# A change to a kernel

A Trainium2 kernel in raw Bass. Each change is traced through the code before it is run; then its result is given, and at the end why.

## The inputs

The reference program's inputs, by name, type and shape:

~~~text
x: float32 [50000, 128]
src: int32 [25000]
dst: int32 [25000]
edge_attr_128: float32 [25000, 128]
edge_attr_16: float32 [25000, 16]
edge_attr_4: float32 [25000, 4]
edge_type_5: int32 [25000]
node_vec1: float32 [50000, 1]
L0_gnn_W: float32 [4, 128, 128]
L0_gnn_We: float32 [4, 128, 128]
L0_gnn_att_src: float32 [4, 128]
L0_gnn_att_dst: float32 [4, 128]
L0_gnn_att_edge: float32 [4, 128]
L0_gnn_bias: float32 [4, 128]
L0_gnn_ln_gamma: float32 [4, 128]
L0_gnn_ln_beta: float32 [4, 128]
L1_gnn_relvecs: float32 [3, 5, 128]
L1_gnn_lin_w: float32 [3, 128, 128]
L1_gnn_lin_b: float32 [3, 128]
L1_gnn_ln_w: float32 [3, 128]
L1_gnn_ln_b: float32 [3, 128]
L2_gnn_Ws0: float32 [128, 128]
L2_gnn_Wn0: float32 [128, 128]
L2_gnn_b0: float32 [128]
L2_gnn_Ws1: float32 [128, 128]
L2_gnn_Wn1: float32 [128, 128]
L2_gnn_b1: float32 [128]
L2_gnn_Ws2: float32 [128, 128]
L2_gnn_Wn2: float32 [128, 128]
L2_gnn_b2: float32 [128]
L3_gnn_W_sc0: float32 [32, 32]
L3_gnn_W_sc1: float32 [32, 32]
L3_gnn_W_l10: float32 [32, 32]
L3_gnn_W_l11: float32 [32, 32]
L3_gnn_W_mlp1: float32 [16, 64]
L3_gnn_W_mlp2: float32 [64, 128]
L3_gnn_W_l2a: float32 [32, 32]
L3_gnn_W_l2b: float32 [32, 32]
L3_gnn_W_l2c: float32 [32, 32]
L3_gnn_W_l2d: float32 [32, 32]
L3_gnn_A0: float32 [32, 1]
L3_gnn_A1: float32 [32, 1]
~~~

## The kernel

This version passes the check below. Parts that the changes do not touch are left out, as marked.

~~~python
from contextlib import ExitStack
import concourse.bass as bass
from concourse import mybir
F32 = mybir.dt.float32
U8 = mybir.dt.uint8
I32 = mybir.dt.int32
U32 = mybir.dt.uint32
ALU = mybir.AluOpType
ACT = mybir.ActivationFunctionType
AX_X = mybir.AxisListType.X
P = 128
D = 128
KT = 4
BLOCK = P * KT
# ... lines 15 to 19 left out
TW = 132
T0W = 136
ONE, AS, AD, MAP = 128, 129, 130, 132
XB, NA = T0W, T0W + D
REC = 32
R_DST, R_SRC, R_TYPE, R_SH, R_LEN, R_TE = 0, 1, 2, 4, 8, 24
# ... lines 26 to 32 stand in the diff
    def mark(self, ins):
        self.k += 1
        ins.then_inc(self.sem, 1)
        return self.k
    def need(self, k):
        self.eng.wait_ge(self.sem, self.base + k)
    def run(self, ins):
        self.need(self.mark(ins))
    def close(self):
        assert self.k <= self.per, self.k
        if self.k < self.per:
            self.eng.sem_inc(self.sem, self.per - self.k)
class Block:
    def __init__(self, n, i, m):
        self.n, self.i, self.m, self.s2, self.s4, self.t4 = n, i, m, m % 2, m % 4, i + m // 4
class Pass:
# ... lines 49 to 56 left out
    def sb(self, name, shape, dt=F32):
        return self.ctx.enter_context(self.nc.sbuf_tensor(f"{self.name}_{name}", shape, dt))
    def ps(self, name, banks=1):
        return self.ctx.enter_context(self.nc.psum_tensor(f"{self.name}_{name}", [P, 512] if banks == 1 else [P, banks, 512], F32))
    def sem(self, name):
        self.owned.append(self.nc.alloc_semaphore(f"{self.name}_{name}"))
        return self.owned[-1]
    def sems(self, name, n):
        return [self.sem(f"{name}{k}") for k in range(n)]
    def block(self):
        return self.ctx.enter_context(self.nc.Block())
def spread(ap, n):
    return ap.unsqueeze(1).to_broadcast([ap.shape[0], n, ap.shape[1]])
def fan(ap, n):
    return ap.unsqueeze(2).to_broadcast([ap.shape[0], ap.shape[1], n])
def backward(ap):
    (ps, pn), (fs, fn) = ap.ap
    return bass.AP(ap.tensor, ap.offset + fs * (fn - 1), [[ps, pn], [-fs, fn]])
def done(eng, sem, b, back=0):
    if not isinstance(b.n, int) or b.n >= back:
        eng.wait_ge(sem, b.n + (1 - back))
def landed(eng, sems, b, back=0, each=16):
    if not isinstance(b.n, int) or b.n >= back:
        eng.wait_ge(sems[b.s4], (b.t4 + (1 if back == 0 else 0)) * each)
# ... lines 81 to 85 left out
def times(eng, steps, n, loop=True):
# ... lines 87 to 104 left out
class Kernel:
# ... lines 106 to 108 left out
        self.G = C // KT
# ... lines 110 to 112 left out
        self.KG = self.G
        self.HALF = K // 2
        self.ND = K * P
        assert self.HALF <= P and K % 2 == 0 and self.NBLK % 2 == 0
    def dram(self, name, shape, dt=F32):
        return self.nc.dram_tensor(name, shape, dt, kind="Internal").ap()
    def dense_at(self, ap, n, f0=0, f1=None):
        v = ap[0:self.NP, f0:f1 if f1 else ap.shape[1]]
        return v.rearrange("(b p k) d -> b p k d", p=P, k=KT)[bass.ds(n, 1)].rearrange("b p k d -> (b p) k d")
    def slot_at(self, ap, base, n, f1=None):
        v = ap[base:base + self.ND, 0:f1 if f1 else ap.shape[1]]
        return v.rearrange("(b p k) d -> b p k d", p=P, k=KT)[bass.ds(n, 1)].rearrange("b p k d -> (b p) k d")
    def build(self):
        nc, C, K, NP, ND, HALF, KG = self.nc, self.C, self.K, self.NP, self.ND, self.HALF, self.KG
        self.rec_s = self.dram("records", (1 + ND + 1, REC))
        self.rec_d = self.rec_s[1:1 + ND]
        self.same_d = self.dram("same_as_before", (ND,), U8)
        self.ic_d = self.dram("slot_shares", (ND,))
        self.terms_d = self.dram("logit_terms_of_edges", (2, 4, P, K))
        self.t0w = self.dram("gat_rows0", (NP, 2 * T0W))
        self.t0 = self.t0w[:, 0:T0W]
        self.d0 = self.dram("gat_slots0", (ND, D))
        self.tab = [None] + [self.dram(f"gat_rows{l}", (NP + ND, TW)) for l in range(1, 4)]
# ... lines 136 to 142 stand in the diff
        self.hTs = [self.dram(f"sage_slots_t{l}", (KG, P, BLOCK)) for l in range(3)]
        self.based = self.dram("base_slots", (ND, D))
        self.f = self.dram("features", (NP + ND, D))
        with ExitStack() as ctx:
            def keep(name, shape, dt=F32):
                return ctx.enter_context(nc.sbuf_tensor(name, shape, dt))
# ... lines 149 to 161 left out
            with ExitStack() as gat:
# ... lines 163 to 170 left out
                self.Wg = gat.enter_context(nc.sbuf_tensor("Wg", [P, 4, TW], F32))
                self.cg = gat.enter_context(nc.sbuf_tensor("cg", [P, 4, TW], F32))
# ... lines 173 to 182 left out
                self.H = gat.enter_context(nc.sbuf_tensor("H", [P, K, T0W], F32))
                self.lt = gat.enter_context(nc.sbuf_tensor("logit_terms", [P, 2, K], F32))
                self.pw = gat.enter_context(nc.sbuf_tensor("pw", [P, K], F32))
                self.pl = gat.enter_context(nc.sbuf_tensor("pl", [P, K], F32))
                self.te2 = gat.enter_context(nc.sbuf_tensor("te2", [P, K], F32))
                first = 0
                for l in range(4):
# ... lines 190 to 192 left out
                        self.plain_rows(l, first, (self.NBLK - first) // (4 - l))
                        first += (self.NBLK - first) // (4 - l)
                    with ExitStack() as marks:
                        self.same = marks.enter_context(nc.sbuf_tensor(f"same_run{l}", [P, ND], U8))
                        self.soft(l)
# ... lines 198 to 204 stand in the diff
            for l in range(3):
                self.run(f"s{l}", lambda q: SageSlots(self, q, l))
            self.run("tp", lambda q: PathSlots(self, q))
    def plain_rows(self, l, lo, n):
        with Pass(self.nc, f"p{l}") as q:
# ... lines 210 to 215 left out
        block = q.block()
        @block.sync
        def _(sp):
            times(sp, [x for s in streams for x in s.sync(sp)], self.KG)
            for s in streams:
                s.stores_landed(sp)
        @block.gpsimd
        def _(pool):
            for s in streams:
                s.gpsimd(pool)
        @block.tensor
        def _(pe):
            times(pe, [x for s in streams for x in s.tensor(pe)], self.KG)
            for s in streams:
                s.last_tensor(pe)
        @block.scalar
        def _(act):
            times(act, [x for s in streams for x in s.scalar(act)], self.KG)
        @block.vector
        def _(v):
            times(v, [x for s in streams for x in s.vector(v)], self.KG)
            for s in streams:
                s.last_vector(v)
    def records(self):
        a, C, G, K, NP, rec_s, ident = self.a, self.C, self.G, self.K, self.NP, self.rec_s, self.ident
        ND = self.ND
        NJ = NP // P
        with Pass(self.nc, "rec") as q:
            rec = q.sb("rec", [P, C, REC])
# ... lines 245 to 257 left out
            wld, ld, eld = q.sem("weights_in"), q.sem("loaded"), q.sems("edges_in", 4)
            idr, wt, wtk, vm, vk = (q.sem(n) for n in ("ident_ready", "we_turned", "we_kept", "vte_made", "vte_kept"))
            tr, tk, dm, dk = (q.sem(n) for n in ("edges_turned", "edges_kept", "dots_made", "dots_kept"))
# ... lines 261 to 264 left out
            def _(sp):
# ... lines 266 to 271 left out
                def load(b):
                    done(sp, tr, b, 4)
                    sp.dma_start(ea[:, b.s4, :, :], e_v[bass.ds(b.n, 1)].rearrange("g p k d -> (g p) k d")).then_inc(eld[b.s4], 16)
# ... lines 275 to 293 left out
            def _(pool):
                pool.memset(ident[:, :], 0.0).then_inc(idr, 1)
                pool.wait_ge(idr, 1)
                pool.affine_select(out=ident[:, :], in_=ident[:, :], compare_op=ALU.not_equal, fill=1.0,
                                   base=0, pattern=[[-1, P]], channel_multiplier=1).then_inc(idr, 1)
# ... lines 299 to 304 left out
            def _(pe):
# ... lines 306 to 315 left out
                def turn(b):
                    landed(pe, eld, b)
                    done(pe, tk, b, 2)
                    for k in range(KT):
                        mm = pe.transpose(psE[b.s2][:, k * P:(k + 1) * P], ea[:, b.s4, k, :], ident[:, :])
                    mm.then_inc(tr, 1)
                def dots(b):
# ... lines 323 to 355 left out
    def order(self):
        a, C, G, ident, rec_d = self.a, self.C, self.G, self.ident, self.rec_d
        moved = self.dram("records_moved", (C * P, REC))
        with Pass(self.nc, "order") as q:
# ... lines 360 to 372 left out
            before = q.sb("before", [P, BLOCK])
            hit = q.sb("hit", [P, 2, BLOCK])
            got = q.sb("got", [P, 1])
            rec = q.sb("rec", [P, REC])
# ... lines 377 to 379 left out
            row_in, row_used, ch, ixr, rec_in, put, gate, mvd, num, vgate = (q.sem(n) for n in ("row_in", "row_used", "steps", "index_ready", "record_in",
# ... lines 381 to 419 left out
            def _(pe):
                pe.wait_ge(on, 1)
                pe.wait_ge(dr, 1)
                pe.matmul(pd[0:1, 0:1], drops[:, :], ones[:, :], start=True, stop=True).then_inc(dm, 1)
# ... lines 424 to 466 left out
    def graph(self):
        K, KG, HALF, ND, ident, rec_s = self.K, self.KG, self.HALF, self.ND, self.ident, self.rec_s
        RW = P + 2
# ... lines 470 to 472 left out
            before = q.sb("before", [HALF, 2, P], U8)
# ... lines 474 to 487 left out
            pr, pc = q.ps("rows", 4), q.ps("cols")
# ... lines 489 to 623 left out
        a, ident, Wg, cg = self.a, self.ident, self.Wg, self.cg
# ... lines 625 to 661 left out
            def _(act):
                act.wait_ge(tr, 1)
                act.activation(WT[:, :, :].rearrange("p l d -> p (l d)"), pt[:, :], ACT.Copy).then_inc(tk, 1)
# ... lines 665 to 689 left out
        a, K, NP, NBLK, ident = self.a, self.K, self.NP, self.NBLK, self.ident
# ... lines 691 to 699 left out
            tr, tk, mm_, om, xm, ir = (q.sem(n) for n in ("turned", "turned_kept", "product_made", "result_ready", "x_ready", "index_ready"))
# ... lines 701 to 704 left out
                def load(b):
                    landed(sp, xstored, b, 4)
                    sp.dma_start(x[:, b.s4, :, 0:D], self.dense_at(a["x"], b.n)).then_inc(xin[b.s4], 16)
                def store(b):
                    done(sp, om, b)
                    sp.sem_inc(gate, 1)
                    sp.dma_start(self.dense_at(self.t0w, b.n, 0, TW), res[:, b.s4]).then_inc(stored[b.s4], 16)
# ... lines 712 to 733 left out
                def turn(b):
                    landed(pe, xin, b)
                    done(pe, tk, b, 2)
                    for k in range(KT):
                        mm = pe.transpose(pT[b.s2][:, k * P:(k + 1) * P], x[:, b.s4, k, 0:D], ident[:, :])
                    mm.then_inc(tr, 1)
# ... lines 740 to 747 left out
            def _(act):
                def keep(b):
                    done(act, tr, b)
                    done(act, mm_, b, 2)
                    act.activation(xT[:, b.s2, :], pT[b.s2][:, :], ACT.Copy).then_inc(tk, 1)
                times(act, [(keep, 0)], NBLK)
# ... lines 754 to 773 left out
        gr, va, bs, ag, s2, rr2, gate, nb, nm = (q.sem(n) for n in ("gamma_done", "x_added", "stats_made", "aggregated", "deviation2_ready",
                                                                 "scale2_ready", "gate", "shift_ready", "normed"))
        return e, xin, gr, va, bs, ag, s2, rr2, gate, nb, nm
    def end_steps(self, parts, y_of, rr, y_ready, r_ready, x_at, stored, gamma_row):
        e, xin, gr, va, bs, ag, s2, rr2, gate, nb, nm = parts
# ... lines 779 to 846 left out
        K, HALF, ident, H = self.K, self.HALF, self.ident, self.H
# ... lines 848 to 866 left out
            def _(sp):
                sp.dma_start(self.same[:, :], self.same_d.partition_broadcast(P)).then_inc(held, 16)
                sp.wait_ge(held, 16)
# ... lines 870 to 958 left out
            def _(act):
                act.wait_ge(dn, 1)
                act.activation(self.pw[:, :], self.pw[:, :], ACT.Exp)
                act.activation(self.pl[:, :], self.pl[:, :], ACT.Exp).then_inc(ex, 1)
    def slots(self, l):
        K, KG, NP, ND, ident, H = self.K, self.KG, self.NP, self.ND, self.ident, self.H
        end = l == 3
        with Pass(self.nc, f"d{l}") as q:
            hs = q.sb("hs", [P, 4, KT, D])
# ... lines 968 to 985 left out
                wm, rsc, om, ac = (q.sem(n) for n in ("product_made", "scaled", "result_ready", "heads_kept"))
# ... lines 987 to 990 left out
                def load(b):
                    done(sp, um, b, 4)
                    sp.dma_start(hs[:, b.s4], self.slot_at(here, base, b.n, D)).then_inc(hin[b.s4], 16)
                def store(b):
                    if end:
                        done(sp, nm, b)
                        sp.dma_start(self.slot_at(self.n0, NP, b.n), e_out[:, b.s4]).then_inc(stored[b.s4], 16)
                    else:
                        done(sp, om, b)
                        sp.dma_start(self.slot_at(self.tab[l + 1], NP, b.n), res[:, b.s4]).then_inc(stored[b.s4], 16)
# ... lines 1001 to 1005 left out
                def turn(b):
                    done(pe, um, b)
                    done(pe, scn, b, 2)
                    for k in range(KT):
                        mm = pe.transpose(pT[b.s2][:, k * P:(k + 1) * P], u[:, b.s4, k, :], ident[:, :])
                    mm.then_inc(tr, 1)
# ... lines 1012 to 1023 left out
                def rows(b):
                    done(pe, scn, b)
                    done(pe, gr, b, 2)
                    for k in range(KT):
                        mm = pe.transpose(pY[b.s2][:, k * P:(k + 1) * P], yT[:, b.s4, k * P:(k + 1) * P], ident[:, :])
                    mm.then_inc(yr, 1)
# ... lines 1030 to 1059 left out
            def _(v):
# ... lines 1061 to 1067 left out
                def run_sums(b):
# ... lines 1069 to 1079 left out
                def scale(b):
# ... lines 1081 to 1095 left out
        self.sb = keep("sage_b", [P, 3])
        self.Wl = keep("Wl", [P, 2 * D])
        self.nak = keep("nak", [P, self.NBLK * KT])
    def plain_constants(self):
        a, ND, nc, ident = self.a, self.ND, self.nc, self.ident
        with Pass(nc, "plain") as q:
# ... lines 1102 to 1108 left out
            ld, ch, vr, sr, tr, st_ = (q.sem(n) for n in ("loaded", "steps", "variance_ready", "deviation_ready", "rows_ready", "stored"))
# ... lines 1110 to 1130 left out
            def _(act):
                act.wait_ge(vr, 1)
                act.activation(rs[:, 0, :], mv[:, :, 1], ACT.Sqrt, bias=self.eps_c[:, 0:1]).then_inc(sr, 1)
# ... lines 1134 to 1173 left out
    def constants(self):
        a, K, NP, ND, nc, keep = self.a, self.K, self.NP, self.ND, self.nc, self.keep
# ... lines 1176 to 1178 left out
        self.Wo = keep("Wo", [P, 2, D + 1])
        self.nakD, self.kk = keep("nakD", [P, K]), keep("kk", [P, K])
        self.idx2 = keep("idx2", [P, K], U32)
        with Pass(nc, "const") as q:
# ... lines 1183 to 1193 left out
            def _(sp):
# ... lines 1195 to 1202 left out
                sp.dma_start(self.Wo[:, :, :], a["L3_out"]).then_inc(ld, 16)
# ... lines 1204 to 1206 left out
            def _(pool):
                pool.iota(pn[:, 0:1], [[1, 1]], base=ND, channel_multiplier=1, allow_small_or_imprecise_dtypes=True)
                pool.iota(pn[:, 1:2], [[1, 1]], base=ND, channel_multiplier=1, allow_small_or_imprecise_dtypes=True).then_inc(ir, 1)
            @block.vector
            def _(v):
# ... lines 1212 to 1229 left out
                    st.run(v.tensor_tensor(w[:, :, :], w[:, :, :], centre(w[:, :, :], m[:, o:o + 3]), ALU.add))
                v.tensor_copy(self.bb2[:, :], bb[:, 2, :])
                st.run(v.tensor_scalar(self.Wo[:, :, :], self.Wo[:, :, :], 1.0 / 8 / 4 / 8, None, ALU.mult))
                st.run(v.tensor_scalar(self.Wo[0:MUL, 1, :], self.Wo[0:MUL, 1, :], 3.0 ** -0.5, None, ALU.mult))
                st.run(v.tensor_tensor(self.Wo[:, :, 0:D], self.Wo[:, :, 0:D], centre(self.Wo[:, :, 0:D], m[:, 9:11]), ALU.add))
# ... lines 1235 to 1320 stand in the diff
    def stores_landed(self, sp):
        pass
    def gpsimd(self, pool):
        pass
    def tensor(self, pe):
# ... lines 1326 to 1334 left out
def all_landed(eng, sems, n):
    r = len(sems)
    for j in range(r):
        eng.wait_ge(sems[j], len(range(j, n, r)) * 16)
# ... lines 1339 to 1341 left out
class RelSlots(Stream):
    def __init__(self, kn, q, l):
        self.kn, self.l, self.last = kn, l, l == 2
        self.G = q.sb("G", [P, 4, KT, D])
        self.oh = q.sb("oh", [8, 4, BLOCK])
        self.mT = q.sb("mT", [P, 2, BLOCK])
        self.agT = q.sb("agT", [P, 4, BLOCK])
# ... lines 1349 to 1353 left out
        self.pw = [q.ps(f"w{j}") for j in range(2)]
        self.gin, self.ohin, self.pin = (q.sems(n, 4) for n in ("rows_in", "kinds_in", "before_in"))
        if l < 2:
            self.stored, self.ystored = q.sems("stored", 4), q.sems("y_stored", 4)
        (self.mtm, self.mtk, self.scn, self.wm, self.scd, self.pb, self.ym, self.sq, self.sdm, self.rrd) = (
            q.sem(n) for n in ("messages_made", "messages_kept", "summed", "product_made", "means_ready", "bias_added", "mixed",
                               "squares_made", "deviation_ready", "scale_ready"))
        if self.last:
# ... lines 1362 to 1369 left out
            self.tstored, self.rstored = q.sems("turned_stored", 4), q.sems("rows_stored", 4)
# ... lines 1371 to 1375 left out
    def sync(self, sp):
        kn, l = self.kn, self.l
        def load(b):
            done(sp, self.mtm, b, 4)
            sp.dma_start(self.oh[:, b.s4, :], kn.oh_d[:, bass.ds(b.n * BLOCK, BLOCK)]).then_inc(self.ohin[b.s4], 16)
# ... lines 1381 to 1389 left out
        def store(b):
            done(sp, self.um, b)
            sp.dma_start(kn.slot_at(kn.rt[l + 1], 0, b.n), self.u[:, b.s4]).then_inc(self.stored[b.s4], 16)
# ... lines 1393 to 1405 left out
        kn, l = self.kn, self.l
# ... lines 1407 to 1415 left out
    def tensor(self, pe):
        kn, l = self.kn, self.l
        def messages(b):
# ... lines 1419 to 1426 left out
        def product(b):
# ... lines 1428 to 1432 left out
        def turn(b):
            done(pe, self.nm, b)
            done(pe, self.ntk, b, 1)
            for k in range(KT):
                mm = pe.transpose(self.pn[:, k * P:(k + 1) * P], self.nrm[:, b.s4, k, :], kn.ident[:, :])
            mm.then_inc(self.ntr, 1)
        def rows(b):
            done(pe, self.ntk, b)
            done(pe, self.rk, b, 1)
            for k in range(KT):
                mm = pe.matmul(self.pr[:, k * P:(k + 1) * P], self.nT[:, b.s2, k * P:(k + 1) * P], kn.Wn[:, 0, :], start=True, stop=True)
            mm.then_inc(self.rm, 1)
        return [(product, 3)] + ([(turn, 9), (rows, 10)] if self.last else []) + [(messages, 1)]
    def scalar(self, act):
        kn, l = self.kn, self.l
# ... lines 1448 to 1462 left out
        def square(b):
# ... lines 1464 to 1469 left out
        def deviation(b):
# ... lines 1471 to 1473 left out
        def norm(b):
            done(act, self.ntr, b, 4)
            self.e["norm"](act)(b)
        def keep_turned(b):
            done(act, self.ntr, b)
            done(act, self.rm, b, 2)
            if not isinstance(b.n, int) or b.n >= 2:
                act.wait_ge(self.tstored[(b.m + 2) % 4], (b.i + (b.m - 2) // 4 + 1) * 16)
            act.activation(self.nT[:, b.s2, :], self.pn[:, :], ACT.Copy).then_inc(self.ntk, 1)
# ... lines 1483 to 1489 left out
    def vector(self, v):
        kn, l = self.kn, self.l
        def run_sums(b):
# ... lines 1493 to 1499 left out
        def mix(b):
            done(v, self.scd, b)
            if l:
                done(v, self.pb, b)
            v.tensor_tensor(self.y[:, b.s4], self.y[:, b.s4], self.prev[:, b.s4] if l else spread(kn.br[:, 0, :], KT), ALU.add).then_inc(self.ym, 1)
        def scale(b):
# ... lines 1506 to 1508 left out
        def norm(b):
# ... lines 1510 to 1529 left out
class SageSlots(Stream):
    def __init__(self, kn, q, l):
        self.kn, self.l, self.last = kn, l, l == 2
        self.G = q.sb("G", [P, 4, KT, D])
        self.hT = q.sb("hT", [P, 4, BLOCK])
        self.R = R = 2 if self.last else 4
        self.agT = q.sb("agT", [P, R, BLOCK])
# ... lines 1537 to 1541 left out
        self.gin, self.hin, self.stored, self.tstored = (q.sems(n, 4) for n in ("rows_in", "own_in", "stored", "turned_stored"))
        self.shin = None if l else q.sems("shares_in", 4)
        (self.tr, self.scn, self.shr, self.ownm, self.zm, self.tk, self.rm, self.rk) = (
            q.sem(n) for n in ("turned", "summed", "means_ready", "own_made", "mixed", "result_kept", "rows_made", "rows_kept"))
# ... lines 1546 to 1549 left out
            self.base = q.sb("base", [P, 2, KT, D])
# ... lines 1551 to 1558 left out
    def sync(self, sp):
        kn, l = self.kn, self.l
        def load(b):
            done(sp, self.ownm, b, 4)
            sp.dma_start(self.hT[:, b.s4, :], kn.hTs[l][bass.ds(b.n, 1)].rearrange("b p n -> (b p) n")).then_inc(self.hin[b.s4], 16)
# ... lines 1564 to 1573 left out
        def store(b):
            done(sp, self.rk, b)
            sp.dma_start(kn.slot_at(kn.f if self.last else kn.st[l + 1], kn.NP, b.n), self.res[:, b.s4]).then_inc(self.stored[b.s4], 16)
# ... lines 1577 to 1585 left out
        kn = self.kn
# ... lines 1587 to 1594 left out
    def tensor(self, pe):
        kn, l = self.kn, self.l
        def turn(b):
            landed(pe, self.gin, b, 0, 16 * KT)
            done(pe, self.scn, b, 2)
            for k in range(KT):
                mm = pe.transpose(self.pt[b.s2][:, k * P:(k + 1) * P], self.G[:, b.s4, k, :], kn.ident[:, :])
            mm.then_inc(self.tr, 1)
# ... lines 1603 to 1606 left out
        def rows(b):
# ... lines 1608 to 1634 left out
    def scalar(self, act):
        kn, l = self.kn, self.l
# ... lines 1637 to 1649 left out
        def square(b):
# ... lines 1651 to 1653 left out
        def deviation(b):
# ... lines 1655 to 1674 left out
    def vector(self, v):
        kn, l = self.kn, self.l
        def run_sums(b):
# ... lines 1678 to 1680 left out
            run_scan(v, kn, b, self.agT[:, b.m % self.R, :], self.agT[:, (b.m - 1) % self.R, BLOCK - 1:BLOCK], self.pt[b.s2][:, :]).then_inc(self.scn, 1)
        def means(b):
# ... lines 1683 to 1686 left out
            v.tensor_tensor(self.sT[:, b.s4, :], self.agT[:, b.m % self.R, :], kn.shareb[:, bass.ds(b.n * BLOCK, BLOCK)], ALU.mult).then_inc(self.shr, 1)
# ... lines 1688 to 1695 left out
        def scale(b):
            done(v, self.sdm, b)
            done(v, self.nzk, b, 4)
            v.reciprocal(self.rr[:, b.s4, :], self.sd[:, b.s4, :]).then_inc(self.rrd, 1)
        def attr(b):
# ... lines 1701 to 1703 left out
            v.tensor_tensor(self.na[:, b.s4, :], self.rr[:, b.s4, :], kn.nakD[:, bass.ds(b.n * KT, KT)], ALU.mult).then_inc(self.nar, 1)
        def base(b):
# ... lines 1706 to 1711 left out
                last = v.scalar_tensor_tensor(self.base[:, b.s2, k, :], self.pr[:, 0, k * D:(k + 1) * D], self.na[:, b.s4, k:k + 1], self.nz[:, b.s2, k, :], ALU.mult, ALU.add)
            last.then_inc(self.bm, 1)
        if self.last:
            return [(base, 6), (scale, 5), (run_sums, 2), (attr, 5), (add_own, 3), (means, 2), (add_n1, 3)]
        return [(run_sums, 2), (add_own, 3), (means, 2)]
class PathSlots(Stream):
# ... lines 1718 to 1748 stand in the diff
        bound_o = pool.to_reg(kn.NP - 1)
        LATE = 8
        def place(g):
            pool.wait_ge(self.om, g + 1)
            for k in range(KT):
                c = g * KT + k
                pool.indirect_dma_start(kn.out, bass.IndirectOffsetOnAxis(kn.put_i[:, c:c + 1], 0), self.v[:, g % 4, k, :], None,
                                        bounds_check=bound_o, oob_is_err=False).then_inc(self.stored[g % 4], 16)
        for g in range(kn.KG):
            if g >= 4:
                pool.wait_ge(self.mm, g - 3)
            for k in range(KT):
                c = g * KT + k
                pool.indirect_dma_start(self.G[:, g % 4, k, :], None, kn.f, bass.IndirectOffsetOnAxis(kn.idx[:, c:c + 1], 0),
                                        bounds_check=bound, oob_is_err=False).then_inc(self.gin[g % 4], 16)
            if g >= LATE:
                place(g - LATE)
        for g in range(kn.KG - LATE, kn.KG):
            place(g)
        for j in range(4):
# ... lines 1769 to 1774 stand in the diff
            for h in range(2):
                for k in range(KT):
                    mm = pe.transpose(self.pt[:, h, k * P:(k + 1) * P], self.msg[:, b.s2, k, h, :], kn.ident[:, :])
# ... lines 1778 to 1792 stand in the diff
            done(act, self.sq, b, 1)
            for k in range(KT):
                last = act.activation(self.junk[:, k, :], self.v[:, b.s4, k, :], ACT.Square, scale=D ** -0.5, accum_out=self.ss[:, b.s4, k:k + 1])
            last.then_inc(self.sq, 1)
        def deviation(b):
# ... lines 1798 to 1821 stand in the diff
            done(v, self.wm, b, 2)
            for h in range(2):
                last = run_scan(v, kn, b, self.agT[:, b.s2, h, :], self.agT[:, (b.m - 1) % 2, h, BLOCK - 1:BLOCK], self.pt[:, h, :])
            last.then_inc(self.scn, 1)
# ... lines 1826 to 1841 stand in the diff
            v.reciprocal(self.rr[:, b.s4, :], self.sd[:, b.s4, :]).then_inc(self.rrd, 1)
# ... lines 1843 to 1849 stand in the diff
        HALF, K = kn.HALF, kn.K
        self.lt = q.sb("fill", [HALF, 2, 2, P])
        self.ends = q.sb("ends", [HALF, 2])
        self.crow = q.sb("crow", [1, K + 1])
        self.ccol = q.sb("ccol", [HALF, 2])
        self.adm, self.erow = kn.pw, kn.te2
        self.terms, self.tin = kn.lt if l else q.sb("terms", [P, 2, K]), q.sem("terms_in")
        self.ch, self.turned = q.sem("fill_steps"), q.sem("fill_turned")
# ... lines 1858 to 1860 left out
    def tensor(self, pe):
        kn, HALF, ident, pA, pB = self.kn, self.kn.HALF, self.kn.ident, self.pA, self.pB
# ... lines 1863 to 1865 left out
        mm.then_inc(self.turned, 1)
# ... lines 1867 to 1869 left out
        mm.then_inc(self.turned, 1)
# ... lines 1871 to 1873 left out
        mm.then_inc(self.turned, 1)
# ... lines 1875 to 1877 left out
        mm.then_inc(self.turned, 1)
        pe.wait_ge(self.ch, 10)
    def vector(self, v):
        kn, K, HALF, pA, pB = self.kn, self.kn.K, self.kn.HALF, self.pA, self.pB
# ... lines 1882 to 1885 left out
        v.wait_ge(self.turned, 1)
# ... lines 1887 to 1889 left out
        v.wait_ge(self.turned, 2)
# ... lines 1891 to 1893 left out
        v.wait_ge(self.turned, 3)
# ... lines 1895 to 1897 left out
        v.wait_ge(self.turned, 4)
# ... lines 1899 to 1905 left out
def gather_rows(kn, pool, got, table, index, rows, width, before=()):
# ... lines 1907 to 1919 left out
        self.kn = kn
# ... lines 1921 to 1925 left out
        kn, dg = self.kn, self.dg
# ... lines 1927 to 1935 left out
        kn = self.kn
# ... lines 1937 to 1959 left out
        self.kn, self.l = kn, l
# ... lines 1961 to 1966 left out
        kn = self.kn
# ... lines 1968 to 1976 left out
class PlainLayers(Stream):
    GAP = 2
    WORK = ((3, 4), (2, 2), (1, 0))
    def __init__(self, kn, q):
        self.kn = kn
# ... lines 1982 to 1989 left out
        self.stored = {l: q.sems(f"stored{l}_", 4) for l in (1, 2, 3)}
        self.tr, self.tk, self.pm, self.om, self.sq, self.sm, self.sdm, self.rrd = (
            {l: q.sem(f"{n}{l}") for l in (1, 2, 3)} for n in ("turned", "turned_kept", "product_made", "result_ready", "squares_made", "sums_ready",
                                                               "deviation_ready", "scale_ready"))
# ... lines 1994 to 2003 left out
    def bank_free(self, pe, sems, b, j):
        turn, e = b.n + self.WORK[j][1], j - 2
# ... lines 2006 to 2023 left out
    def sync(self, sp):
        kn = self.kn
        def load(b):
            done(sp, self.sq[1], b, 4)
            done(sp, self.tr[1], b, 4)
            sp.dma_start(self.hx[:, b.s4], kn.dense_at(kn.t0w, b.n, 0, D)).then_inc(self.hin[b.s4], 16)
        def store(b, l, j):
            done(sp, self.om[l], b)
            sp.dma_start(kn.dense_at(kn.tab[l], b.n), self.res[l][:, b.s4]).then_inc(self.stored[l][b.s4], 16)
# ... lines 2033 to 2036 left out
    def tensor(self, pe):
        kn = self.kn
        def turn(b, l, j):
            self.ready(pe, b, l)
            self.bank_free(pe, self.tk, b, j)
            for k in range(KT):
                mm = pe.transpose(self.pT[self.bank(b, j)][:, k * P:(k + 1) * P], self.rows_of(b, l)[:, k, :], kn.ident[:, :])
            mm.then_inc(self.tr[l], 1)
# ... lines 2045 to 2051 left out
        turns, products = self.each(turn), self.each(product, 1)
        return [s for pair in zip(products, turns) for s in pair] + self.ends()
    def scalar(self, act):
        kn = self.kn
# ... lines 2056 to 2077 left out
        kn = self.kn
# ... lines 2079 to 2102 left out
        self.kn, self.lo, self.n = kn, lo, n
# ... lines 2104 to 2109 left out
        self.base, self.f = t("base", 4), t("f", 2)
# ... lines 2111 to 2113 left out
        self.pt, self.ph, self.pr, self.pz, self.pzr, self.p1, self.p2, self.pS = (q.ps(f"pl_p_{name}") for name in ("t", "h", "r", "z", "zr", "1", "2", "S"))
# ... lines 2115 to 2117 left out
        self.gate = q.sem("pl_gate")
# ... lines 2119 to 2130 left out
    def rows(self, ap, b, f0=0, f1=None):
        return self.kn.dense_at(ap, b.n + self.lo, f0, f1)
# ... lines 2133 to 2136 left out
        kn = self.kn
        def load(b):
            done(sp, self.on_added_x, b, 4)
            sp.dma_start(self.hx[:, b.s4], self.rows(kn.tab[3], b, 0, D)).then_inc(self.hin[b.s4], 16)
# ... lines 2141 to 2163 left out
        kn = self.kn
# ... lines 2165 to 2168 left out
        def turn(b):
            done(pe, self.on_n1, b)
            done(pe, self.rows_kept[0], b, 1)
            for k in range(KT):
                mm = pe.transpose(self.pt[:, k * P:(k + 1) * P], self.u[:, b.s2, k, :], kn.ident[:, :])
            mm.then_inc(self.on_turned, 1)
# ... lines 2175 to 2202 left out
        def products(b):
            done(pe, self.on_z_kept, b)
            done(pe, self.on_based, b, 1)
            done(pe, self.on_features, b, 1)
            for k in range(KT):
                zT, o = self.zT[:, 0, k * P:(k + 1) * P], slice(k * D, (k + 1) * D)
                pe.matmul(self.p2[:, o], zT, kn.Wl[:, D:2 * D], start=True, stop=True)
                pe.matmul(self.p1[:, o], zT, kn.Wl[:, 0:D], start=True, stop=True)
                mm = pe.matmul(self.pzr[:, o], zT, kn.ident[:, :], start=True, stop=True)
            mm.then_inc(self.on_products, 1)
        return [(s, lag + 2, self.n) for s, lag in ((last, 6), (rows2, 6), (turn, 4), (rows1, 5), (hidden2, 5), (sums_z, 6), (products, 6), (rows0, 4), (hidden1, 4))]
    def scalar(self, act):
        kn, eps = self.kn, self.kn.eps_c[:, 0:1]
# ... lines 2216 to 2292 left out
        kn = self.kn
# ... lines 2294 to 2388 left out
def kernel(**inputs):
# ... lines 2390 to 2395 left out
    C = -(-E // BLOCK) * KT
    NP = -(-N // BLOCK) * BLOCK
# ... lines 2398 to 2401 left out
    def rows(v, n):
        w = _np.zeros((n,) + v.shape[1:], v.dtype)
        w[:v.shape[0]] = v
        return w
# ... lines 2406 to 2438 left out
    for h, (s, v, al) in enumerate((("W_l2a", "W_l2d", "A0"), ("W_l2b", "W_l2c", "A1"))):
# ... lines 2440 to 2457 left out
~~~

## The check

Each version is built for the chip and then run in the instruction-level simulator with its race detector on. The run must end, and the outputs must be finite and agree with the reference within bounds. A version can fail by a data race, a semaphore race, a deadlock, NaN or inf, wrong values, a read of memory that it has not written, or a refusal by the build. The simulator fills memory that was never written with NaN and refuses most reads of bytes that still belong to an earlier tile.

## Change 1, to the kernel above

~~~diff
--- before.py
+++ after.py
@@ -26,7 +26,6 @@
 MUL = 32
 PEEL = 10
 RING = 8
-EW = 320
 class Chain:
     def __init__(self, eng, sem, i, per):
         self.eng, self.sem, self.base, self.per, self.k = eng, sem, i * per, per, 0
@@ -136,7 +135,6 @@
         self.xd = self.dram("x_slots", (ND, D))
         self.n0 = self.dram("n0_rows", (NP + ND, D))
         self.oh_d = self.dram("kinds", (8, ND))
-        self.we_d = self.dram("edge_weights", (ND, EW))
         self.rt = [None] + [self.dram(f"rel_rows{l}", (ND + P, D)) for l in (1, 2)]
         self.ry = [self.dram(f"rel_y{l}", (ND, D)) for l in (0, 1)]
         self.st = [self.dram(f"sage_rows{l}", (NP + ND, D)) for l in range(3)]
@@ -198,7 +196,6 @@
                         self.slots(l)
             self.same = keep("same_run", [P, ND], U8)
             self.constants()
-            self.mlp()
             for l in range(3):
                 self.run(f"r{l}", lambda q: RelSlots(self, q, l))
             self.shareb = keep("share_rows", [P, ND])
@@ -1235,86 +1232,6 @@
                 for l in range(2):
                     v.tensor_scalar(self.nbb[:, l, :], bb[:, l, :], -1.0, None, ALU.mult)
                     st.run(v.tensor_tensor(self.relv[:, l + 1, :], self.relv[:, l + 1, :], bb8[:, l, :], ALU.add))
-    def mlp(self):
-        a, KG, ident = self.a, self.KG, self.ident
-        with Pass(self.nc, "mlp") as q:
-            le = q.sb("le", [P, 4, KT, 16])
-            sh = q.sb("sh", [P, 4, KT, 4])
-            lT = q.sb("lT", [KT * 16, 2, P])
-            hs = q.sb("hs", [64, 2, KT * P])
-            U = q.sb("U", [P, 4, KT, EW])
-            W1 = q.sb("W1", [KT * 16, KT, 64])
-            W2 = q.sb("W2", [64, 192])
-            pl_, ph = [q.ps(f"l{j}") for j in range(2)], [q.ps(f"h{j}") for j in range(2)]
-            pw = [q.ps(f"w{j}", 2) for j in range(2)]
-            cst, lin_, stored = q.sem("constants"), q.sems("edges_in", 4), q.sems("stored", 4)
-            gate, tr, tk, hm, hk, wm, um = (q.sem(n) for n in ("gate", "turned", "turned_kept", "hidden_made", "hidden_kept", "weights_made", "result_ready"))
-            block = q.block()
-            def rows(n, f0, f1):
-                return self.rec_d.rearrange("(b k e) w -> b e k w", k=KT, e=P)[bass.ds(n, 1)].rearrange("b e k w -> (b e) k w")[:, :, f0:f1]
-            @block.sync
-            def _(sp):
-                sp.dma_start(W1[:, :, :], a["L3_gnn_W_mlp1"]).then_inc(cst, 16)
-                sp.dma_start(W2[:, :], a["L3_gnn_W_mlp2"]).then_inc(cst, 16)
-                def load(b):
-                    done(sp, tr, b, 4)
-                    done(sp, um, b, 4)
-                    sp.dma_start(le[:, b.s4], rows(b.n, R_LEN, R_LEN + 16)).then_inc(lin_[b.s4], 16)
-                    sp.dma_start(sh[:, b.s4], rows(b.n, R_SH, R_SH + 4)).then_inc(lin_[b.s4], 16)
-                def store(b):
-                    done(sp, um, b)
-                    sp.dma_start(self.slot_at(self.we_d, 0, b.n), U[:, b.s4]).then_inc(stored[b.s4], 16)
-                times(sp, [(load, 0), (store, 4)], KG)
-                for j in range(4):
-                    sp.wait_ge(stored[j], len(range(j, KG, 4)) * 16)
-            @block.tensor
-            def _(pe):
-                pe.wait_ge(cst, 32)
-                def turn(b):
-                    landed(pe, lin_, b, 0, 32)
-                    done(pe, tk, b, 2)
-                    pe.sem_inc(gate, 1)
-                    pe.transpose(pl_[b.s2][0:KT * 16, 0:P], le[:, b.s4].rearrange("p k w -> p (k w)"), ident[:, :]).then_inc(tr, 1)
-                def hidden(b):
-                    done(pe, tk, b)
-                    done(pe, hk, b, 2)
-                    pe.sem_inc(gate, 1)
-                    for k in range(KT):
-                        mm = pe.matmul(ph[b.s2][0:64, k * P:(k + 1) * P], W1[:, k, :], lT[:, b.s2, :], start=True, stop=True)
-                    mm.then_inc(hm, 1)
-                def weights(b):
-                    done(pe, hk, b)
-                    done(pe, um, b, 2)
-                    for k in range(KT):
-                        mm = pe.matmul(pw[b.s2][:, k // 2, (k % 2) * 192:(k % 2 + 1) * 192], hs[:, b.s2, k * P:(k + 1) * P], W2[:, :], start=True, stop=True)
-                    mm.then_inc(wm, 1)
-                times(pe, [(turn, 0), (hidden, 1), (weights, 2)], KG)
-            @block.scalar
-            def _(act):
-                def keep_turned(b):
-                    done(act, tr, b)
-                    done(act, hm, b, 2)
-                    act.activation(lT[:, b.s2, :], pl_[b.s2][0:KT * 16, 0:P], ACT.Copy).then_inc(tk, 1)
-                def keep_hidden(b):
-                    done(act, hm, b)
-                    done(act, wm, b, 2)
-                    act.activation(hs[:, b.s2, :], ph[b.s2][0:64, :], ACT.Silu, scale=0.25).then_inc(hk, 1)
-                times(act, [(keep_turned, 0), (keep_hidden, 1)], KG)
-            @block.vector
-            def _(v):
-                def mix(b):
-                    done(v, wm, b)
-                    landed(v, lin_, b, 0, 32)
-                    landed(v, stored, b, 4)
-                    for h in range(2):
-                        w = pw[b.s2][:, h, 0:384].rearrange("p (k w) -> p k w", k=2)
-                        v.tensor_tensor(U[:, b.s4, 2 * h:2 * h + 2, 0:D], w[:, :, 0:D], fan(sh[:, b.s4, 2 * h:2 * h + 2, 0], D), ALU.mult)
-                        for k in range(2):
-                            for o, c in ((D, D), (D + 96, D + MUL)):
-                                last = v.tensor_tensor(U[:, b.s4, 2 * h + k, o:o + 96].rearrange("p (u m) -> p u m", m=3), fan(w[:, k, c:c + MUL], 3),
-                                                       spread(sh[:, b.s4, 2 * h + k, 1:4], MUL), ALU.mult)
-                    last.then_inc(um, 1)
-                times(v, [(mix, 2)], KG)
 class Stream:
     def sync(self, sp):
         return []
@@ -1718,31 +1635,44 @@
     def __init__(self, kn, q):
         self.kn = kn
         self.G = q.sb("G", [P, 4, KT, D])
-        self.U = q.sb("U", [P, 2, KT, EW])
-        self.t3 = q.sb("t3", [P, 1, KT, 96])
+        self.rec = q.sb("rec", [P, 4, KT, REC])
+        self.lT = q.sb("lT", [KT * REC, 2, P])
+        self.hs = q.sb("hs", [64, 2, BLOCK])
+        self.U = q.sb("U", [P, 2, KT, D])
+        self.w = q.sb("ws", [P, 2, KT, 2 * MUL])
+        self.W1, self.W2 = q.sb("W1", [KT * REC, KT, 64]), q.sb("W2", [64, D + 2 * MUL])
+        self.t3, self.dot, self.g0 = q.sb("t3", [P, KT, 96]), q.sb("dot", [P, KT, MUL]), q.sb("g0", [P, KT, MUL])
         self.msg = q.sb("msg", [P, 2, KT, 2, D])
         self.agT = q.sb("agT", [P, 2, 2, BLOCK])
-        self.base = q.sb("base", [P, 2, KT, D])
+        self.base = q.sb("base", [P, 4, KT, D])
         self.al = q.sb("al", [P, 2, KT])
         self.v = q.sb("v", [P, 4, KT, D])
         self.junk = q.sb("junk", [P, KT, D])
         self.ss, self.sd, self.rr = (q.sb(n, [P, 4, KT]) for n in ("ss", "sd", "rr"))
         self.pt = q.ps("t", 2)
-        self.pw = [q.ps(f"w{j}", 2) for j in range(2)]
+        self.pw = q.ps("w", 2)
+        self.pl, self.ph, self.pu = q.ps("l"), q.ps("h"), q.ps("u", 2)
         self.gin, self.stored = q.sems("rows_in", 4), q.sems("placed", 4)
-        self.uin, self.bin_ = q.sems("weights_in", 2), q.sems("base_in", 2)
-        (self.a1, self.mm, self.tr, self.scn, self.wm, self.alm, self.vm, self.sq, self.sdm, self.rrd, self.om) = (
-            q.sem(n) for n in ("dots_ready", "messages_ready", "turned", "summed", "product_made", "alpha_ready",
+        self.zeroed, self.cst, self.lin, self.bin_ = q.sem("weights_zeroed"), q.sem("constants"), q.sems("records_in", 4), q.sems("base_in", 4)
+        (self.lr, self.lk, self.hm, self.hk, self.um, self.uk) = (
+            q.sem(n) for n in ("lengths_turned", "lengths_kept", "hidden_made", "hidden_kept", "weights_made", "weights_kept"))
+        (self.a1, self.a2, self.a3, self.mm, self.tr, self.scn, self.wm, self.alm, self.vm, self.sq, self.sdm, self.rrd, self.om) = (
+            q.sem(n) for n in ("products_ready", "scalars_ready", "dots_ready", "messages_ready", "turned", "summed", "product_made", "alpha_ready",
                                "mixed", "squares_made", "deviation_ready", "scale_ready", "result_ready"))
     def sync(self, sp):
         kn = self.kn
+        sp.wait_ge(self.zeroed, 1)
+        for k in range(KT):
+            sp.dma_start(self.W1[k * REC + R_LEN:k * REC + R_LEN + 16, k, :], kn.a["L3_gnn_W_mlp1"][16 * k:16 * k + 16, k, :]).then_inc(self.cst, 16)
+        sp.dma_start(self.W2[:, :], kn.a["L3_gnn_W_mlp2"]).then_inc(self.cst, 16)
         def load(b):
-            done(sp, self.mm, b, 2)
-            sp.dma_start(self.U[:, b.s2], kn.slot_at(kn.we_d, 0, b.n)).then_inc(self.uin[b.s2], 16)
+            done(sp, self.mm, b, 4)
+            rows = kn.rec_d.rearrange("(b k e) w -> b e k w", k=KT, e=P)[bass.ds(b.n, 1)].rearrange("b e k w -> (b e) k w")
+            sp.dma_start(self.rec[:, b.s4], rows).then_inc(self.lin[b.s4], 16)
         def load_base(b):
-            done(sp, self.vm, b, 2)
-            sp.dma_start(self.base[:, b.s2], kn.slot_at(kn.based, 0, b.n)).then_inc(self.bin_[b.s2], 16)
-        return [(load, 0), (load_base, 4)]
+            done(sp, self.vm, b, 4)
+            sp.dma_start(self.base[:, b.s4], kn.slot_at(kn.based, 0, b.n)).then_inc(self.bin_[b.s4], 16)
+        return [(load, 0), (load_base, 3)]
     def gpsimd(self, pool):
         kn = self.kn
         bound = pool.to_reg(kn.NP + kn.ND - 1)
@@ -1769,6 +1699,23 @@
             pool.wait_ge(self.stored[j], len(range(j, kn.KG, 4)) * 16 * KT)
     def tensor(self, pe):
         kn = self.kn
+        pe.wait_ge(self.cst, 16 * (KT + 1))
+        def turn_lengths(b):
+            landed(pe, self.lin, b)
+            done(pe, self.lk, b, 1)
+            pe.transpose(self.pl[:, 0:P], self.rec[:, b.s4].rearrange("p k w -> p (k w)"), kn.ident[:, :]).then_inc(self.lr, 1)
+        def hidden(b):
+            done(pe, self.lk, b)
+            done(pe, self.hk, b, 1)
+            for k in range(KT):
+                mm = pe.matmul(self.ph[0:64, k * P:(k + 1) * P], self.W1[:, k, :], self.lT[:, b.s2, :], start=True, stop=True)
+            mm.then_inc(self.hm, 1)
+        def weights(b):
+            done(pe, self.hk, b)
+            done(pe, self.uk, b, 1)
+            for k in range(KT):
+                mm = pe.matmul(self.pu[:, k // 2, (k % 2) * 192:(k % 2 + 1) * 192], self.hs[:, b.s2, k * P:(k + 1) * P], self.W2[:, :], start=True, stop=True)
+            mm.then_inc(self.um, 1)
         def turn(b):
             done(pe, self.mm, b)
             done(pe, self.scn, b, 1)
@@ -1778,15 +1725,31 @@
             mm.then_inc(self.tr, 1)
         def product(b):
             done(pe, self.scn, b)
-            done(pe, self.vm, b, 2)
+            done(pe, self.vm, b, 1)
             for k in range(KT):
                 for h in range(2):
-                    mm = pe.matmul(self.pw[b.s2][:, k // 2, (k % 2) * (D + 1):(k % 2 + 1) * (D + 1)], self.agT[:, b.s2, h, k * P:(k + 1) * P], kn.Wo[:, h, :],
+                    mm = pe.matmul(self.pw[:, k // 2, (k % 2) * (D + 1):(k % 2 + 1) * (D + 1)], self.agT[:, b.s2, h, k * P:(k + 1) * P], kn.Wo[:, h, :],
                                    start=(h == 0), stop=(h == 1))
             mm.then_inc(self.wm, 1)
-        return [(product, 4), (turn, 2)]
+        return [(hidden, 2), (product, 6), (turn, 4), (weights, 2), (turn_lengths, 1)]
     def scalar(self, act):
         kn = self.kn
+        def keep_lengths(b):
+            done(act, self.lr, b)
+            done(act, self.hm, b, 2)
+            act.activation(self.lT[:, b.s2, :], self.pl[:, 0:P], ACT.Copy).then_inc(self.lk, 1)
+        def keep_hidden(b):
+            done(act, self.hm, b)
+            done(act, self.um, b, 2)
+            act.activation(self.hs[:, b.s2, :], self.ph[0:64, :], ACT.Silu, scale=0.25).then_inc(self.hk, 1)
+        def keep_weights(b):
+            done(act, self.um, b)
+            done(act, self.mm, b, 2)
+            for k in range(KT):
+                act.activation(self.U[:, b.s2, k, :], self.pu[:, k // 2, (k % 2) * 192:(k % 2) * 192 + D], ACT.Copy, scale=self.rec[:, b.s4, k, R_SH:R_SH + 1])
+            for h in range(2):
+                last = act.activation(self.w[:, b.s2, 2 * h:2 * h + 2, :], self.pu[:, h, 0:384].rearrange("p (k w) -> p k w", k=2)[:, :, D:192], ACT.Copy)
+            last.then_inc(self.uk, 1)
         def square(b):
             done(act, self.vm, b)
             done(act, self.sdm, b, 4)
@@ -1798,24 +1761,31 @@
             done(act, self.sq, b)
             done(act, self.rrd, b, 4)
             act.activation(self.sd[:, b.s4, :], self.ss[:, b.s4, :], ACT.Sqrt, bias=kn.eps_c[:, 0:1]).then_inc(self.sdm, 1)
-        return [(deviation, 7), (square, 6)]
+        return [(keep_hidden, 2), (square, 7), (deviation, 8), (keep_weights, 2), (keep_lengths, 1)]
     def vector(self, v):
         kn = self.kn
-        def here(sems, b):
-            v.wait_ge(sems[b.s2], (b.i * 2 + b.m // 2 + 1) * 16)
+        v.memset(self.W1[:, :, :], 0.0).then_inc(self.zeroed, 1)
+        def products(b):
+            landed(v, self.gin, b, 0, 16 * KT)
+            done(v, self.uk, b)
+            done(v, self.a3, b, 1)
+            sh = self.rec[:, b.s4, :, R_SH + 1:R_SH + 4].unsqueeze(2).to_broadcast([P, KT, MUL, 3])
+            v.tensor_tensor(self.t3[:, :, :].rearrange("p k (u m) -> p k u m", m=3), self.G[:, b.s4, :, MUL:].rearrange("p k (u m) -> p k u m", m=3), sh, ALU.mult).then_inc(self.a1, 1)
+        def scalars(b):
+            done(v, self.mm, b, 1)
+            v.tensor_tensor(self.g0[:, :, :], self.G[:, b.s4, :, 0:MUL], self.w[:, b.s2, :, MUL:2 * MUL], ALU.mult).then_inc(self.a2, 1)
         def dots(b):
-            landed(v, self.gin, b, 0, 16 * KT)
-            here(self.uin, b)
+            done(v, self.a1, b)
             done(v, self.mm, b, 1)
-            v.tensor_tensor(self.t3[:, 0], self.G[:, b.s4, :, MUL:], self.U[:, b.s2, :, D:D + 96], ALU.mult).then_inc(self.a1, 1)
+            v.tensor_reduce(self.dot[:, :, :], self.t3[:, :, :].rearrange("p k (u m) -> p k u m", m=3), AX_X, ALU.add).then_inc(self.a3, 1)
         def messages(b):
             done(v, self.tr, b, 2)
-            v.tensor_tensor(self.msg[:, b.s2, :, 0, :], self.G[:, b.s4], self.U[:, b.s2, :, 0:D], ALU.mult)
-            for k in range(KT):
-                v.tensor_tensor(self.msg[:, b.s2, k, 1, MUL:].rearrange("p (u m) -> p u m", m=3), fan(self.G[:, b.s4, k, 0:MUL], 3),
-                                self.U[:, b.s2, k, D + 96:EW].rearrange("p (u m) -> p u m", m=3), ALU.mult)
-            done(v, self.a1, b)
-            v.tensor_reduce(self.msg[:, b.s2, :, 1, 0:MUL], self.t3[:, 0].rearrange("p k (u m) -> p k u m", m=3), AX_X, ALU.add).then_inc(self.mm, 1)
+            v.tensor_tensor(self.msg[:, b.s2, :, 0, :], self.G[:, b.s4], self.U[:, b.s2], ALU.mult)
+            done(v, self.a2, b)
+            sh = self.rec[:, b.s4, :, R_SH + 1:R_SH + 4].unsqueeze(2).to_broadcast([P, KT, MUL, 3])
+            v.tensor_tensor(self.msg[:, b.s2, :, 1, MUL:].rearrange("p k (u m) -> p k u m", m=3), self.g0[:, :, :].unsqueeze(3).to_broadcast([P, KT, MUL, 3]), sh, ALU.mult)
+            done(v, self.a3, b)
+            v.tensor_tensor(self.msg[:, b.s2, :, 1, 0:MUL], self.dot[:, :, :], self.w[:, b.s2, :, 0:MUL], ALU.mult).then_inc(self.mm, 1)
         def run_sums(b):
             done(v, self.tr, b)
             done(v, self.scn, b, 1)
@@ -1826,16 +1796,16 @@
         def alpha(b):
             done(v, self.wm, b)
             done(v, self.vm, b, 2)
-            v.tensor_tensor(self.al[:, b.s2, :].rearrange("p (h k) -> p h k", h=2), self.pw[b.s2][:, :, D:2 * (D + 1):D + 1],
+            v.tensor_tensor(self.al[:, b.s2, :].rearrange("p (h k) -> p h k", h=2), self.pw[:, :, D:2 * (D + 1):D + 1],
                             kn.kk[:, bass.ds(b.n * KT, KT)].rearrange("p (h k) -> p h k", h=2), ALU.mult).then_inc(self.alm, 1)
         def mix(b):
             done(v, self.alm, b)
-            here(self.bin_, b)
+            landed(v, self.bin_, b)
             done(v, self.sq, b, 4)
             landed(v, self.stored, b, 4, 16 * KT)
             for k in range(KT):
-                last = v.scalar_tensor_tensor(self.v[:, b.s4, k, :], self.pw[b.s2][:, k // 2, (k % 2) * (D + 1):(k % 2) * (D + 1) + D], self.al[:, b.s2, k:k + 1],
-                                              self.base[:, b.s2, k, :], ALU.mult, ALU.add)
+                last = v.scalar_tensor_tensor(self.v[:, b.s4, k, :], self.pw[:, k // 2, (k % 2) * (D + 1):(k % 2) * (D + 1) + D], self.al[:, b.s2, k:k + 1],
+                                              self.base[:, b.s4, k, :], ALU.mult, ALU.add)
             last.then_inc(self.vm, 1)
         def scale(b):
             done(v, self.sdm, b)
@@ -1843,7 +1813,7 @@
         def norm(b):
             done(v, self.rrd, b)
             v.tensor_tensor(self.v[:, b.s4], self.v[:, b.s4], fan(self.rr[:, b.s4, :], D), ALU.mult).then_inc(self.om, 1)
-        return [(alpha, 5), (scale, 7), (run_sums, 3), (mix, 5), (norm, 7), (dots, 1), (messages, 1)]
+        return [(run_sums, 5), (alpha, 6), (scale, 8), (mix, 6), (norm, 8), (products, 3), (scalars, 3), (dots, 3), (messages, 3)]
 class Logits:
     def __init__(self, kn, q, l, banks=None):
         self.kn, self.l = kn, l
~~~

### Trace

1. Hunks in order.
   - `EW` goes; `we_d` (DRAM) goes; the call `self.mlp()` and its method go, with their buffers, banks and semaphores.
   - `PathSlots.__init__`: new SBUF `rec`, `lT`, `hs`, `w`, `W1`, `W2`, `dot`, `g0`; `U` narrows to D; `base` goes to 4 slots. PSUM `pw` drops from two pairs to one pair; new `pl`, `ph`, `pu`. New semaphores.
   - `sync`: constants, whole-record loads, base ring of 4.
   - `tensor`: `turn_lengths`, `hidden`, `weights`; single `pw`; new lags.
   - `scalar`: `keep_lengths`, `keep_hidden`, `keep_weights`; new lags.
   - `vector`: memset of `W1`; `products`, `scalars`, `dots`, `messages` rewritten; `mix`, `alpha` reindexed; new lags.

2. Removed block. The only printed reader of `we_d` was the `load` of `PathSlots`, which is replaced. `gate`, `lin_` and the other semaphores were local to the "mlp" pass. No printed wait on them survives.

3. PSUM. `pt` takes 2 banks, `pw` 2, `pl` 1, `ph` 1, `pu` 2: 8 in all. The Trainium skill (PSUM) gives 8 banks of 2 KiB per partition, so the pass fills PSUM exactly. Outside the passes, `keep` allocates with `sbuf_tensor` only, and "tp" has one printed stream. It fits.

4. SBUF per partition. Removed: 10240 (`U`) + 1536 + 4096 = 15872. Added: rec 2048, lT 1024, hs 4096, U 4096, ws 2048, W1 1024, W2 768, t3 1536, dot 512, g0 512, base 8192 = 25856. Growth is 9984 bytes. The persistent tensors depend on K and on left-out lines, so the total cannot be formed.

5. Names. Within the pass the PSUM names are t, w, l, h, u and the SBUF weights are "ws", not "w". "U" and "u" differ in case. No clash is printed.

6. Constants. Vector emits `v.memset(self.W1...).then_inc(self.zeroed, 1)` before its steps; sync waits `zeroed` for 1, then sends four DMAs to partitions 8–23, 40–55, 72–87, 104–119 and one for `W2`. That is 5 × 16 = 80, and `pe.wait_ge(self.cst, 16 * (KT + 1))` is 80, the full total, so no partial completion can satisfy it. The old `W1` was [64, KT, 64] loaded whole; rows 16k..16k+16 at column k are the block that multiplies sub-block k's lengths. In the transposed record, sub-block k's lengths sit at rows 32k+8..32k+23. The two agree, provided the old matrix is zero off that block, which the old product with all 64 rows needed to separate the k's.

7. Does a full-width record bring NaN into the product? `turn_lengths` transposes all 32 columns, and `hidden` multiplies columns outside 8..23 by zero. Zero times NaN is NaN. The old pass read only 4..7 and 8..23. Columns 3 and some of 24..31 have no printed name or writer; the record pass's fill lines are left out. What is printed is that records are full-width rows (`rec` [P, C, REC], `moved` (C*P, REC)). Whether every column is finite is not shown, so this remains the main open risk and not a finding.

8. Record indexing. `rec_d` is viewed "(b k e) w", block n as [e, k, w], exactly the old view without the column slice. Old `U[p, k]` was stored and reloaded by the same `slot_at`, so edge (p, k) is unchanged.

9. Record ring, 4 slots. `load` of block 4 waits `mm` ≥ 1. Readers of block 0 are PE (`lr`), ScalarE (scale operand, before `uk`) and VectorE. `products` waits `uk` ≥ 1, and `uk` follows `um`, `hk`, `hm`, `lk`, `lr`; all precede `mm` = 1. The load's arrival reaches ScalarE and VectorE by the same chain from `landed(pe, self.lin, b)`. At block 5: slot 1, `lin[1]` ≥ 32, two loads of 16. Closed.

10. Length path, block 5. `pl`: the transpose waits `lk` ≥ 5, so block 4 has been copied out. `lT[1]`: `keep_lengths` waits `hm` ≥ 4, past block 3's product. `ph`: `hidden` waits `hk` ≥ 5. `hs[1]`: `keep_hidden` waits `um` ≥ 4. `pu`: `weights` waits `uk` ≥ 5. `U[1]`, `w[1]`: `keep_weights` waits `mm` ≥ 4. Every overwrite follows its last reader, and no bank has two engines in it unordered.

11. Vector temporaries. `t3`: `products` waits `a3` ≥ b, past the earlier reduce; `dots` waits `a1`. `g0`: `scalars` waits `mm` ≥ b, past its reader; `messages` waits `a2`. `dot`: `dots` waits `mm` ≥ b; the last multiply waits `a3`. The Trainium skill (VectorE) warns that DRAIN does not make a same-engine read-after-write safe; each such pair here has its semaphore. `msg[s2]` waits `tr` ≥ b-1.

12. Arithmetic. Old: the sum over m of G·(w_D·sh_m) for dots, and G0·(w_{D+32}·sh_m). New: w_D times the sum of G·sh, and (G0·w_{D+32})·sh. `w[..., 0:32]` is columns 128..159 and `w[..., 32:64]` is 160..191, copied from `[:, :, D:192]`. `U` is columns 0..127 scaled by `rec[..., R_SH]`. Equal but for rounding. All 128 columns of `msg` half 1 are written.

13. Operand legality. The `sh` operand [P, KT, MUL, 3] has three free dims with a zero step; the Trainium skill names `s3s3d3_tt` as three 3-D patterns and counts channels apart from the steps, so three free dims fit. `scale=` with a [P, 1] operand is an ACTIVATE form the skill allows as a per-partition pointer; for Copy it speaks only of special operand handling, so some doubt stays. Outputs are fp32, and each VectorE op has at most one PSUM tensor. The matmul is K=128, M=64, N=128.

14. Single `pw`. `product(b)` waits `vm` ≥ b, so block b-1's `mix` has finished. `alpha` reads before `mix`, which waits `alm`. PE and VectorE never share the banks. `al[s2]` keeps its wait on `vm` back 2.

15. Base ring. Block 6: slot 2, `load_base` waits `vm` ≥ 3 (block 2 mixed), `mix` waits `bin_[2]` ≥ 32. Correct.

16. Deadlock at turn T=20, in list order. PE: hidden 18 needs `lk` of 18 (ScalarE turn 19); product 14 needs `scn` of 14 (Vector turn 19); turn 16 needs `mm` of 16 (turn 19) and `scn` of 15 (Vector, first step of turn 20); weights 18 needs `hk` of 18 (ScalarE, first step of turn 20, after hidden 18); turn_lengths 19. ScalarE then needs `vm` of 13, `um` of 18, `lr` of 19, each already issued in that order. Vector: run_sums 15 needs `tr` of 15 (turn 19); alpha 14 needs `wm` of 14 (PE turn 20, second); scale 12 needs `sdm` of 12 (ScalarE third); products 17 needs `uk` of 17 (turn 19). No cycle. First turns drop the back waits; the tail only drains.

17. Pool. Iteration 20 gathers after `mm` ≥ 17 (block 16, turn 19), then `place(12)` waits `om` ≥ 13, which norm gives at Vector turn 20. `mix(14)` in that turn needs block 10's placement, from pool iteration 18. `products` 17 needs gather 17. No cycle. The largest lag is 8; `RelSlots` uses 10.

18. Weighing. Space, order, semaphores and arithmetic close. The riskiest new access is the full-width `rec` transpose of step 7: its arrival is closed by `landed(pe, self.lin, b)`, while the finiteness of its unused columns rests on left-out lines. A pass is forecast, with NaN next and a build refusal (SBUF total, Copy with pointer scale) after it.

Verdict before the run: it passes the check (chance of passing: 75 in 100).

### Result

The version passed the check. It also gave the right result on a Trainium2 chip.

## Why change 1 passed

A near version deadlocked:

~~~text
DeadlockException: Deadlock detected!
simulate(): machine quiescent with 41 timeline(s) still parked — deadlock:
  core 0 I-34396: parked on SemWait { wait: SyncWait { sync_type: semaphore, id: 125, ant_name: Some("tp_messages_ready"), wait_mode: sem_ge_imm, wait_value: Some(4), wait_reg: None }, receive_overhead_ns: 0 }
  core 0 I-34558: parked on SemWait { wait: SyncWait { sync_type: semaphore, id: 125, ant_name: Some("tp_messages_ready"), wait_mode: sem_ge_imm, wait_value: Some(4), wait_reg: None }, receive_overhead_ns: 8 }
[cut]
~~~

From that version to this one (the hunks that bear on the fault; 5 others are left out):

~~~diff
--- before.py
+++ after.py
@@ -1671,12 +1671,12 @@
             sp.dma_start(self.rec[:, b.s4], rows).then_inc(self.lin[b.s4], 16)
         def load_base(b):
-            done(sp, self.vm, b, 2)
-            sp.dma_start(self.base[:, b.s2], kn.slot_at(kn.based, 0, b.n)).then_inc(self.bin_[b.s2], 16)
-        return [(load, 0), (load_base, 7)]
+            done(sp, self.vm, b, 4)
+            sp.dma_start(self.base[:, b.s4], kn.slot_at(kn.based, 0, b.n)).then_inc(self.bin_[b.s4], 16)
+        return [(load, 0), (load_base, 3)]
     def gpsimd(self, pool):
         kn = self.kn
         bound = pool.to_reg(kn.NP + kn.ND - 1)
         bound_o = pool.to_reg(kn.NP - 1)
-        LATE = 11
+        LATE = 8
         def place(g):
             pool.wait_ge(self.om, g + 1)
@@ -1814,5 +1814,5 @@
             done(v, self.rrd, b)
             v.tensor_tensor(self.v[:, b.s4], self.v[:, b.s4], fan(self.rr[:, b.s4, :], D), ALU.mult).then_inc(self.om, 1)
-        return [(scale, 9), (run_sums, 6), (alpha, 7), (mix, 7), (norm, 9), (products, 4), (scalars, 4), (dots, 4), (messages, 4)]
+        return [(run_sums, 5), (alpha, 6), (scale, 8), (mix, 6), (norm, 8), (products, 3), (scalars, 3), (dots, 3), (messages, 3)]
 class Logits:
     def __init__(self, kn, q, l, banks=None):
~~~

The easiest place to break is the sync queue, where `load` and `load_base` share one in-order stream. `load(b)` waits `done(sp, self.mm, b, 4)`, so `load(7)` waits for `mm` 4, which comes from `messages(3)`.

In the near version `(load_base, 7)` put `load_base(0)` behind `load(7)` in turn 7. Vector ran `mix(0)` in its turn 7, ahead of `messages(3)`, which had lag 4. `mix(0)` waited for the base load, the base load waited behind `load(7)`, and `load(7)` waited for `messages(3)`. The printed "tp_messages_ready" waits for 4 fit `load(7)` and, likely, Pool's `pool.wait_ge(self.mm, g - 3)` at g = 7; the message names no engine.

Here `(load_base, 3)` issues `load_base(0)` in turn 3, with no wait on `mm` before it. In general `mix(b)` runs in turn b+6, while `load_base(b)` stands behind `load(b+3)`, which needs `messages(b-1)` of turn b+2.

The near `LATE = 11` held a second cycle, which that run did not reach: `mix(4)` in turn 11 needs `place(0)` at g = 11, behind `mm` 8 from `messages(7)`, later in turn 11. With `LATE = 8`, `place(0)` comes at g = 8, behind `mm` 5 from `messages(4)` in turn 7, before `mix(4)` in turn 10. The rule, in-order queues closing a wait cycle, comes from the code.

The trace in hindsight. Step 17 closed the Pool cycle correctly: `place(10)` at iteration 18 precedes `mix(14)` in turn 20. Step 16 checked PE, ScalarE and Vector but left out sync, and step 15 counted `vm` and `bin_` without placing `load_base` behind `load` on its queue. The real risk was therefore closed only in part; `load_base(14)` in sync turn 17 stands behind `load(17)`, which needs `mm` 14 from turn 16, before `mix(14)`.

Step 7 rested on left-out record writers; the result shows that the unused columns brought no NaN into the outputs. It also settles the unformed SBUF total of step 4 and the pointer scale on Copy in step 13.

To carry over. When lags change in a software pipeline, place each load among the other steps of its issuing queue, and check that the wait just ahead of it does not need a step that comes after the load's own consumer. Do the same for a delayed store issued behind a gather's wait.
